# A change to a kernel

A Trainium2 kernel in raw Bass. Each change is traced through the code before it is run; then its result is given, and at the end why.

## The inputs

The reference program's inputs, by name, type and shape:

~~~text
x: float32 [32, 128, 128]
ctx_1024: float32 [32, 128, 128]
L0_attn_Wq: float32 [128, 1024]
L0_attn_Wk: float32 [128, 1024]
L0_attn_Wv: float32 [128, 1024]
L0_attn_Wo: float32 [1024, 128]
L0_attn_betas: float32 [1, 16, 1, 64]
L0_xattn_Wq: float32 [128, 128]
L0_xattn_Wk: float32 [128, 128]
L0_xattn_Wv: float32 [128, 128]
L0_ffn_Wg: float32 [128, 8]
L0_ffn_bg: float32 [8]
L0_ffn_W1: float32 [8, 128, 512]
L0_ffn_b1: float32 [8, 512]
L0_ffn_W2: float32 [8, 512, 128]
L0_ffn_b2: float32 [8, 128]
~~~

## The kernel

This version passes the check below. Parts that the changes do not touch are left out, as marked.

~~~python
from contextlib import ExitStack
import numpy as np
import concourse.bass as bass
from concourse import mybir
F32 = mybir.dt.float32
U32 = mybir.dt.uint32
ALU = mybir.AluOpType
ACT = mybir.ActivationFunctionType
X = mybir.AxisListType.X
P = 128
B = 32
D = 128
H = 16
SEG = 2
L = 64
DK = 64
C = 16
J = L // H
HF = C * DK
BANK = 512
EPS = 1e-5
SM_SCALE = 1.0 / np.sqrt(DK)
E = 8
HID = 512
FT = HID // P
G = 4
NG = B // G
def shape_constants():
    ident = np.eye(P, dtype=np.float32)
    tok = np.arange(P)
    head, seg = (tok % L) // J, tok // L
    same = head[:, None] == head[None, :]
    both = same.astype(np.float32)
    first = (same & (seg[:, None] == 0)).astype(np.float32)
    half = D // 2
    scale_vec = (np.arange(0, D, 2, dtype=np.float32) + np.float32(0.4 * D)) / np.float32(1.4 * D)
    pos = np.arange(P, dtype=np.float32)
    scale = scale_vec[None, :] ** (pos / np.float32(512.0))[:, None]
    freqs = np.float32(1.0) / np.float32(10000.0) ** (np.arange(half, dtype=np.float32) / np.float32(half))
    ang = pos[:, None] * freqs[None, :]
    sin, cos = np.sin(ang), np.cos(ang)
    tabs = []
    for s in (scale, np.float32(1.0) / scale):
        for t in (cos, sin):
            tabs.append(np.repeat(t * s, 2, axis=-1).T)
    diff = pos[None, :] - pos[:, None]
    decay = np.where(diff >= 0, np.float32(0.96875) ** np.maximum(diff, 0), 0.0)
    iota = np.tile(np.arange(E, dtype=np.float32), (P, 1))
    eye_sel = np.zeros((P, E * P), np.float32)
    for e in range(E):
        eye_sel[e, e * P:(e + 1) * P] = 1.0
    cols = [ident, both, first] + tabs + [decay, iota, eye_sel]
    return np.ascontiguousarray(np.concatenate(cols, axis=1).astype(np.float32))
CONST_AT = {}
_at = 0
for _n, _w in (("ident", P), ("both", P), ("first", P), ("qcos", P), ("qsin", P), ("kcos", P), ("ksin", P),
               ("decay", P), ("iota", E), ("eye_sel", E * P)):
    CONST_AT[_n] = (_at, _at + _w)
    _at += _w
NCONST = _at
def run_steps(eng, step, n):
    step(0, 0, True, False)
    step(0, 1, True, True)
    with eng.Fori(1, n // 2) as i:
        step(i, 0, True, True)
        step(i, 1, True, True)
    step(n // 2, 0, False, True)
def is_step(t, *values):
    return isinstance(t, int) and t in values
def norm_act(act, n, ready, sq_ready):
    act.wait_ge(ready, 3)
    act.activation(n["dev"][:, :], n["var"][:, :], ACT.Sqrt).then_inc(sq_ready, 1)
def norm_dve(dve, stats, n, ready, sq_ready):
    mean, var, rstd, tmp = (n[k][:, :] for k in ("mean", "var", "rstd", "tmp"))
# ... lines 75 to 96 left out
def attention_phase(nc, consts, const, r_all, stats, x, Wq, Wk, Wv, Wo, betas, scratch_qv, scratch_v):
    with ExitStack() as ctx:
        def sb(name, shape):
            return ctx.enter_context(nc.sbuf_tensor(name, shape, F32))
        def sem(name):
            return ctx.enter_context(nc.semaphore(name))
        def cst(name):
            return const[:, CONST_AT[name][0]:CONST_AT[name][1]]
        w_k, w_q, w_v = sb("w_k", [P, HF]), sb("w_q", [P, HF]), sb("w_v", [P, HF])
        w_o = sb("w_o", [DK, C, D])
        xT = sb("xT", [P, B + 1, P])
        x_cur = [sb(f"x_cur{i}", [P, P]) for i in range(2)]
# ... lines 109 to 131 left out
        banks = [ctx.enter_context(nc.psum_tensor(f"bank{i}", [P, BANK], F32)) for i in range(8)]
        proj_bank, turn_bank, score_bank, mix_bank = banks[0:2], banks[2:4], banks[4:6], banks[6:8]
        loaded = sem("loaded")
# ... lines 135 to 137 left out
        x_pad, x_staged = sem("x_pad"), sem("x_staged")
# ... lines 139 to 146 left out
        turned, qT_evac, kT_evac = sem("turned"), sem("qT_evac"), sem("kT_evac")
# ... lines 148 to 152 left out
        att_ready, att_evac = sem("att_ready"), sem("att_evac")
        out_ready, res_ready = sem("out_ready"), sem("res_ready")
        NLOAD = 6
        block = ctx.enter_context(nc.Block())
# ... lines 157 to 351 left out
        def _(act):
# ... lines 353 to 357 left out
            def step(half, p, one, two):
# ... lines 359 to 391 left out
                if two:
                    q = 1 - p
                    for f in range(4):
                        act.wait_ge(mem_ready, 4 * u + f + 1)
                        if f == 0 and not (isinstance(t, int) and t <= 2):
                            act.wait_ge(att_ready, 4 * (u - 1))
# ... lines 398 to 499 left out
def retention_phase(nc, const, r_all, stats, ctx_in, Wq, Wk, Wv):
    with ExitStack() as ctx:
        def sb(name, shape):
            return ctx.enter_context(nc.sbuf_tensor(name, shape, F32))
        def sem(name):
            return ctx.enter_context(nc.semaphore(name))
        def cst(name):
            return const[:, CONST_AT[name][0]:CONST_AT[name][1]]
# ... lines 508 to 511 left out
        norm = {n: sb("r_" + n, [P, B]) for n in ("mean", "var", "dev", "rstd", "tmp")}
# ... lines 513 to 520 left out
        names = ("x1t", "cxt", "q", "qr", "k", "kr", "score", "out")
        bank = {n: ctx.enter_context(nc.psum_tensor(f"r_{n}", [P, BANK], F32)) for n in names}
        w_loaded, rot_ready = sem("w_loaded"), sem("rot_ready")
        dev_in, dev_out = sem("dev_in"), sem("dev_out")
# ... lines 525 to 530 left out
        out_done, r_ready, bn_done, stats_done = sem("out_done"), sem("r_ready"), sem("bn_done"), sem("stats_done")
        block = ctx.enter_context(nc.Block())
        @block.sync
        def _(sp):
            sp.dma_start(wq[:, :], Wq).then_inc(w_loaded, 16)
            sp.dma_start(wk[:, :], Wk).then_inc(w_loaded, 16)
            sp.dma_start(wv[:, :], Wv).then_inc(w_loaded, 16)
            def step(half, p, one, two):
                t = 2 * half + p
                if one:
                    if not is_step(t, 0, 1):
                        sp.wait_ge(cx_turned, t - 1)
                    sp.dma_start(cx[p][:, :, :], ctx_in[bass.ds(G * t, G)].rearrange("b p d -> p b d")).then_inc(cx_loaded[p], 16)
            run_steps(sp, step, NG)
        @block.gpsimd
        def _(pool):
            def step(half, p, one, two):
                t = 2 * half + p
                if one:
                    pool.wait_ge(scaled, 4 * t + 2)
                    if not is_step(t, 0, 1):
                        pool.wait_ge(scored, t - 1)
                    pool.tensor_tensor(qh[p][:, :, :], q_cos[:, :, :], q_sin[:, :, :], ALU.add).then_inc(qh_ready, 1)
                    pool.wait_ge(scaled, 4 * t + 4)
                    pool.tensor_tensor(kh[p][:, :, :], k_cos[:, :, :], k_sin[:, :, :], ALU.add).then_inc(kh_ready, 1)
            run_steps(pool, step, NG)
# ... lines 557 to 609 left out
        def _(act):
            norm_act(act, norm, dev_in, dev_out)
            def step(half, p, one, two):
                t = 2 * half + p
                if one:
                    act.wait_ge(cx_turned, t + 1)
                    if not is_step(t, 0):
                        act.wait_ge(v_done, t)
                    act.activation(cxT[:, :, :], bank["cxt"][:, :].rearrange("p (g t) -> p g t", g=G), ACT.Copy).then_inc(cxT_evac, 1)
                    act.wait_ge(x1_turned, t + 1)
                    act.activation(x1T[:, :, :], bank["x1t"][:, :].rearrange("p (g t) -> p g t", g=G), ACT.Copy).then_inc(x1T_evac, 1)
                    act.wait_ge(v_done, t + 1)
                    if not is_step(t, 0, 1):
                        act.wait_ge(out_done, t - 1)
                    act.activation(vh[p][:, :, :], bank["x1t"][:, :].rearrange("p (g t) -> p g t", g=G), ACT.Copy).then_inc(v_evac, 1)
            run_steps(act, step, NG)
# ... lines 626 to 673 left out
def gate_phase(nc, const, r_all, stats, x2T, pick_w, Wg, bg):
    with ExitStack() as ctx:
        def sb(name, shape):
            return ctx.enter_context(nc.sbuf_tensor(name, shape, F32))
        def sem(name):
            return ctx.enter_context(nc.semaphore(name))
        def cst(name):
            return const[:, CONST_AT[name][0]:CONST_AT[name][1]]
        wg, bg_rep = sb("wg", [P, E]), sb("bg_rep", [P, E])
        norm = {n: sb("g_" + n, [P, B]) for n in ("mean", "var", "dev", "rstd", "tmp")}
        x2 = [sb(f"x2_{i}", [P, G, D]) for i in range(2)]
        x2T_cur = [sb(f"x2T_{i}", [P, G, P]) for i in range(2)]
        logits, ex, hot = (sb(n, [P, B, E]) for n in ("logits", "ex", "hot"))
        top, total, inv, index = (sb(n, [P, B]) for n in ("top", "total", "inv", "index"))
        turn = [ctx.enter_context(nc.psum_tensor(f"g_turn{i}", [P, BANK], F32)) for i in range(2)]
        logit_bank = [ctx.enter_context(nc.psum_tensor(f"g_logit{i}", [P, BANK], F32)) for i in range(2)]
        w_loaded, dev_in, dev_out = sem("g_w_loaded"), sem("g_dev_in"), sem("g_dev_out")
        x2_ready, x2_turned, x2T_evac, x2_kept = sem("x2_ready"), sem("x2_turned"), sem("x2T_evac"), sem("x2_kept")
        gated, logit_ready = sem("gated"), sem("logit_ready")
        done, exp_done = sem("gate_done"), sem("gate_exp")
        block = ctx.enter_context(nc.Block())
        @block.sync
        def _(sp):
            sp.dma_start(wg[:, :], Wg).then_inc(w_loaded, 16)
            sp.dma_start(bg_rep[:, :], bg.rearrange("(o e) -> o e", o=1).to_broadcast([P, E])).then_inc(w_loaded, 16)
        @block.tensor
        def _(pe):
            pe.wait_ge(w_loaded, 32)
            def step(half, p, one, two):
                t = 2 * half + p
                u = t - 1
                q = 1 - p
                if one:
                    pe.wait_ge(x2_ready, t + 1)
                    if not is_step(t, 0, 1):
                        pe.wait_ge(x2T_evac, t - 1)
                    for i in range(G):
                        last = pe.transpose(turn[p][:, i * P:(i + 1) * P], x2[p][:, i, :], cst("ident"))
                    last.then_inc(x2_turned, 1)
                if two:
                    pe.wait_ge(x2T_evac, u + 1)
                    if not is_step(t, 1, 2):
                        pe.wait_ge(logit_ready, u - 1)
                    for i in range(G):
                        last = pe.matmul(logit_bank[q][:, i * E:(i + 1) * E], x2T_cur[q][:, i, :], wg[:, :], start=True, stop=True)
                    last.then_inc(gated, 1)
            run_steps(pe, step, NG)
        @block.scalar
        def _(act):
            norm_act(act, norm, dev_in, dev_out)
            def step(half, p, one, two):
                t = 2 * half + p
                if one:
                    act.wait_ge(x2_turned, t + 1)
                    if not is_step(t, 0, 1):
                        act.wait_ge(gated, t - 1)
                        act.wait_ge(x2_kept, 2 * (t - 1))
                    act.activation(x2T_cur[p][:, :, :], turn[p][:, :].rearrange("p (g t) -> p g t", g=G), ACT.Copy).then_inc(x2T_evac, 1)
            run_steps(act, step, NG)
            act.wait_ge(done, 2)
            act.activation(ex[:, :, :], logits[:, :, :], ACT.Exp).then_inc(exp_done, 1)
        @block.gpsimd
        def _(pool):
            def step(half, p, one, two):
                t = 2 * half + p
                if one:
                    pool.wait_ge(x2_ready, t + 1)
                    pool.tensor_copy(r_all[:, bass.ds(G * t, G), :], x2[p][:, :, :]).then_inc(x2_kept, 1)
                    pool.wait_ge(x2T_evac, t + 1)
                    pool.tensor_copy(x2T[:, bass.ds(G * t, G), :], x2T_cur[p][:, :, :]).then_inc(x2_kept, 1)
            run_steps(pool, step, NG)
        @block.vector
        def _(dve):
            norm_dve(dve, stats, norm, dev_in, dev_out)
            dve.wait_ge(w_loaded, 32)
            def step(half, p, one, two):
                t = 2 * half + p
                u = t - 1
                q = 1 - p
                if one:
                    if not is_step(t, 0, 1):
                        dve.wait_ge(x2_turned, t - 1)
                        dve.wait_ge(x2_kept, 2 * (t - 1))
                    for i in range(G):
                        b = G * t + i
                        last = dve.tensor_scalar(x2[p][:, i, :], r_all[:, bass.ds(b, 1), :].rearrange("p o d -> p (o d)"),
                                                 norm["mean"][:, bass.ds(b, 1)], norm["rstd"][:, bass.ds(b, 1)], ALU.subtract, ALU.mult)
                    last.then_inc(x2_ready, 1)
                if two:
                    dve.wait_ge(gated, u + 1)
                    dve.tensor_tensor(logits[:, bass.ds(G * u, G), :], logit_bank[q][:, 0:G * E].rearrange("p (g e) -> p g e", e=E),
                                      bg_rep[:, :].unsqueeze(1).to_broadcast([P, G, E]), ALU.add).then_inc(logit_ready, 1)
            run_steps(dve, step, NG)
            def bc(t):
                return t[:, :].unsqueeze(2).to_broadcast([P, B, E])
# ... lines 769 to 788 left out
            dve.tensor_reduce(index[:, :], hot[:, :, :], X, ALU.min).then_inc(done, 1)
            dve.wait_ge(done, 10)
            dve.tensor_tensor(hot[:, :, :], bc(index), iota, ALU.is_equal).then_inc(done, 1)
            dve.wait_ge(done, 11)
            dve.tensor_tensor(pick_w[:, :, :], hot[:, :, :], bc(top), ALU.mult).then_inc(done, 1)
def dense_phase(nc, x2T, r_all, stats, pick_w, W1, b1, W2, b2, out):
    with ExitStack() as ctx:
        def sb(name, shape):
            return ctx.enter_context(nc.sbuf_tensor(name, shape, F32))
        def sem(name):
            return ctx.enter_context(nc.semaphore(name))
        w1, w2 = sb("w1", [P, E, HID]), sb("w2", [P, E, FT, D])
        b1c, b2r = sb("b1c", [P, E, FT]), sb("b2r", [P, E, D])
        hT = [sb(f"hT{i}", [P, FT, G * P]) for i in range(2)]
        y = sb("y", [P, G, D])
        norm = {n: sb("o_" + n, [P, B]) for n in ("mean", "var", "dev", "rstd", "tmp")}
        o = [sb(f"o_{i}", [P, G, D]) for i in range(2)]
        h_bank = [ctx.enter_context(nc.psum_tensor(f"h_bank{n}", [P, BANK], F32)) for n in range(4)]
        y_bank = [ctx.enter_context(nc.psum_tensor(f"y_bank{n}", [P, BANK], F32)) for n in range(2)]
        loaded, hid, act_done, y_ready, y_added = sem("e_loaded"), sem("hid"), sem("act_done"), sem("y_ready"), sem("y_added")
        y_kept, bn_done, stats_done = sem("y_kept"), sem("e_bn"), sem("e_stats")
        dev_in, dev_out, o_ready = sem("e_dev_in"), sem("e_dev_out"), sem("o_ready")
        stored = [sem(f"stored{i}") for i in range(2)]
        block = ctx.enter_context(nc.Block())
        @block.sync
        def _(sp):
            sp.dma_start(w1[:, :, :], W1.rearrange("e d h -> d e h")).then_inc(loaded, 16)
            sp.dma_start(w2[:, :, :, :], W2.rearrange("e (f p) d -> p e f d", p=P)).then_inc(loaded, 16)
            for e in range(E):
                sp.dma_start(b1c[:, e, :], b1[e:e + 1, :].rearrange("o (f p) -> p (o f)", p=P), allow_slow_non_contiguous=True).then_inc(loaded, 16)
            sp.dma_start(b2r[:, :, :], b2.rearrange("(o e) d -> o e d", o=1).to_broadcast([P, E, D])).then_inc(loaded, 16)
            for g in range(NG):
                sp.wait_ge(o_ready, g + 1)
                sp.dma_start(out[G * g:G * g + G].rearrange("b p d -> p b d"), o[g % 2][:, :, :]).then_inc(stored[g % 2], 16)
            for i in range(2):
                sp.wait_ge(stored[i], 16 * NG // 2)
        @block.tensor
        def _(pe):
            pe.wait_ge(loaded, 16 * (3 + E))
            with pe.Fori(0, NG) as g:
                def second(e):
                    pe.wait_ge(act_done, E * FT * g + FT * (e + 1))
                    if e >= 2:
                        pe.wait_ge(y_added, E * g + e - 1)
                    else:
                        pe.wait_ge(y_added, E * g)
                    for i in range(G):
                        for f in range(FT):
                            last = pe.matmul(y_bank[e % 2][:, i * P:(i + 1) * P], hT[e % 2][:, f, i * P:(i + 1) * P],
                                             w2[:, e, f, :], start=(f == 0), stop=(f == FT - 1))
                    last.then_inc(y_ready, 1)
                for e in range(E):
                    for f in range(FT):
                        pe.wait_ge(act_done, E * FT * g + max(FT * e + f - 3, 0))
                        pe.matmul(h_bank[f][:, :], w1[:, e, f * P:(f + 1) * P],
                                  x2T[:, bass.ds(G * g, G), :].rearrange("p g t -> p (g t)"), start=True, stop=True).then_inc(hid, 1)
                    if e:
                        second(e - 1)
                second(E - 1)
        @block.scalar
        def _(act):
            act.wait_ge(loaded, 16 * (3 + E))
            with act.Fori(0, NG) as g:
                for e in range(E):
                    for f in range(FT):
                        act.wait_ge(hid, E * FT * g + FT * e + f + 1)
                        act.wait_ge(y_ready, E * g + max(e - 1, 0))
                        act.activation(hT[e % 2][:, f, :], h_bank[f][:, :], ACT.Silu, bias=b1c[:, e, f:f + 1]).then_inc(act_done, 1)
            norm_act(act, norm, dev_in, dev_out)
        @block.vector
        def _(dve):
            dve.wait_ge(loaded, 16 * (3 + E))
            with dve.Fori(0, NG) as g:
                for e in range(E):
                    dve.wait_ge(y_ready, E * g + e + 1)
                    for i in range(G):
                        w = pick_w[:, bass.ds(G * g + i, 1), e:e + 1].rearrange("p o c -> p (o c)")
                        xb = r_all[:, bass.ds(G * g + i, 1), :].rearrange("p o d -> p (o d)")
                        last = dve.scalar_tensor_tensor(xb, y_bank[e % 2][:, i * P:(i + 1) * P], w, xb, ALU.mult, ALU.add)
                    last.then_inc(y_added, 1)
                    dve.wait_ge(y_added, E * g + e + 1)
                    for i in range(G):
                        w = pick_w[:, bass.ds(G * g + i, 1), e:e + 1].rearrange("p o c -> p (o c)")
                        xb = r_all[:, bass.ds(G * g + i, 1), :].rearrange("p o d -> p (o d)")
                        last = dve.scalar_tensor_tensor(xb, b2r[:, e, :], w, xb, ALU.mult, ALU.add)
                    last.then_inc(y_kept, 1)
                    dve.wait_ge(y_kept, E * g + e + 1)
                dve.wait_ge(loaded, 16 * (3 + E))
                for i in range(G):
                    last = dve.bn_stats(stats[:, bass.ds(G * g + i, 1), :].rearrange("p o d -> p (o d)"),
                                        r_all[:, bass.ds(G * g + i, 1), :].rearrange("p o d -> p (o d)"))
                last.then_inc(stats_done, 1)
            dve.wait_ge(stats_done, NG)
            norm_dve(dve, stats, norm, dev_in, dev_out)
            for g in range(NG):
                if g >= 2:
                    dve.wait_ge(stored[g % 2], 16 * (g // 2))
                for i in range(G):
                    b = G * g + i
                    last = dve.tensor_scalar(o[g % 2][:, i, :], r_all[:, b, :], norm["mean"][:, b:b + 1], norm["rstd"][:, b:b + 1], ALU.subtract, ALU.mult)
                last.then_inc(o_ready, 1)
def build(nc, x, context, Wq, Wk, Wv, Wo, betas, xWq, xWk, xWv, Wg, bg, W1, b1, W2, b2, consts, out):
    with ExitStack() as ctx:
        const = ctx.enter_context(nc.sbuf_tensor("const", [P, NCONST], F32))
        r_all = ctx.enter_context(nc.sbuf_tensor("r_all", [P, B, D], F32))
        stats = ctx.enter_context(nc.sbuf_tensor("stats", [P, B, 6], F32))
        scratch_qv = nc.dram_tensor("scratch_qv", (B, P, C, 3 * DK), F32, kind="Internal").ap()
        scratch_v = nc.dram_tensor("scratch_v", (B, P, C, DK), F32, kind="Internal").ap()
        attention_phase(nc, consts, const, r_all, stats, x, Wq, Wk, Wv, Wo, betas, scratch_qv, scratch_v)
        retention_phase(nc, const, r_all, stats, context, xWq, xWk, xWv)
        x2T = ctx.enter_context(nc.sbuf_tensor("x2T", [P, B, P], F32))
        pick_w = ctx.enter_context(nc.sbuf_tensor("pick_w", [P, B, E], F32))
        gate_phase(nc, const, r_all, stats, x2T, pick_w, Wg, bg)
        dense_phase(nc, x2T, r_all, stats, pick_w, W1, b1, W2, b2, out)
_NAMES = ["x", "ctx_1024", "L0_attn_Wq", "L0_attn_Wk", "L0_attn_Wv", "L0_attn_Wo", "L0_attn_betas",
          "L0_xattn_Wq", "L0_xattn_Wk", "L0_xattn_Wv", "L0_ffn_Wg", "L0_ffn_bg", "L0_ffn_W1", "L0_ffn_b1",
          "L0_ffn_W2", "L0_ffn_b2"]
def kernel(**inputs):
# ... lines 907 to 912 left out
    for name in _NAMES:
        a = _np.ascontiguousarray(inputs[name])
        arrays[f"in_{name}_dram"] = a
        args.append(nc.dram_tensor(f"in_{name}_dram", a.shape, _mybir.dt.from_np(a.dtype), kind="ExternalInput").ap())
    a = shape_constants()
    arrays["in_consts_dram"] = a
    args.append(nc.dram_tensor("in_consts_dram", a.shape, _mybir.dt.from_np(a.dtype), kind="ExternalInput").ap())
    args.append(nc.dram_tensor("out_0_dram", (B, P, D), F32, kind="ExternalOutput").ap())
# ... lines 921 to 924 left out
~~~

## The check

Each version is built for the chip and then run in the instruction-level simulator with its race detector on. The run must end, and the outputs must be finite and agree with the reference within bounds. A version can fail by a data race, a semaphore race, a deadlock, NaN or inf, wrong values, a read of memory that it has not written, or a refusal by the build. The simulator fills memory that was never written with NaN and refuses most reads of bytes that still belong to an earlier tile.

## Change 1, to the kernel above

~~~diff
--- before.py
+++ after.py
@@ -25,6 +25,7 @@
 FT = HID // P
 G = 4
 NG = B // G
+NT = B + E - 1
 def shape_constants():
     ident = np.eye(P, dtype=np.float32)
     tok = np.arange(P)
@@ -45,26 +46,34 @@
             tabs.append(np.repeat(t * s, 2, axis=-1).T)
     diff = pos[None, :] - pos[:, None]
     decay = np.where(diff >= 0, np.float32(0.96875) ** np.maximum(diff, 0), 0.0)
-    iota = np.tile(np.arange(E, dtype=np.float32), (P, 1))
-    eye_sel = np.zeros((P, E * P), np.float32)
-    for e in range(E):
-        eye_sel[e, e * P:(e + 1) * P] = 1.0
-    cols = [ident, both, first] + tabs + [decay, iota, eye_sel]
+    def row(values):
+        return np.tile(np.asarray(values, np.float32).reshape(1, -1), (P, 1))
+    iota = row(np.arange(E))
+    below = (tok[:, None] < tok[None, :]).astype(np.float32)
+    ones = np.ones((P, P), np.float32)
+    upto = row(np.arange(E)[None, :] <= np.arange(E)[:, None])
+    tile_at = row(np.arange(NT))
+    full = row(P * np.arange(B))
+    cols = [ident, both, first] + tabs + [decay, iota, below, ones, upto, tile_at, full]
     return np.ascontiguousarray(np.concatenate(cols, axis=1).astype(np.float32))
 CONST_AT = {}
 _at = 0
 for _n, _w in (("ident", P), ("both", P), ("first", P), ("qcos", P), ("qsin", P), ("kcos", P), ("ksin", P),
-               ("decay", P), ("iota", E), ("eye_sel", E * P)):
+               ("decay", P), ("iota", E), ("below", P), ("ones", P), ("upto", E * E),
+               ("tile_at", NT), ("full", B)):
     CONST_AT[_n] = (_at, _at + _w)
     _at += _w
 NCONST = _at
-def run_steps(eng, step, n):
-    step(0, 0, True, False)
-    step(0, 1, True, True)
-    with eng.Fori(1, n // 2) as i:
+def run_steps(eng, step, n, peeled=1):
+    for i in range(peeled):
+        step(i, 0, True, i > 0)
+        step(i, 1, True, True)
+    with eng.Fori(peeled, n // 2) as i:
         step(i, 0, True, True)
         step(i, 1, True, True)
-    step(n // 2, 0, False, True)
+    if n % 2:
+        step(n // 2, 0, True, True)
+    step(n // 2, n % 2, False, True)
 def is_step(t, *values):
     return isinstance(t, int) and t in values
 def norm_act(act, n, ready, sq_ready):
@@ -393,8 +402,6 @@
                     q = 1 - p
                     for f in range(4):
                         act.wait_ge(mem_ready, 4 * u + f + 1)
-                        if f == 0 and not (isinstance(t, int) and t <= 2):
-                            act.wait_ge(att_ready, 4 * (u - 1))
                         act.activation(lhs[q][DK:, :, 4 * f:4 * f + 4, :],
                                        mix_bank[f % 2][DK:, :].rearrange("p (n h k) -> p n h k", n=SEG, h=4), ACT.Copy).then_inc(mem_evac, 1)
                 if one:
@@ -497,7 +504,7 @@
                     dve.wait_ge(sq_summed, t + 1)
                     dve.reciprocal(sq_rec[:, :], sq_sum[:, :]).then_inc(sq_inv, 1)
             run_steps(dve, step, B)
-def retention_phase(nc, const, r_all, stats, ctx_in, Wq, Wk, Wv):
+def retention_phase(nc, const, r_all, stats, ctx_in, Wq, Wk, Wv, preload):
     with ExitStack() as ctx:
         def sb(name, shape):
             return ctx.enter_context(nc.sbuf_tensor(name, shape, F32))
@@ -518,9 +525,11 @@
         kh = [sb(f"kh{i}", [P, G, P]) for i in range(2)]
         vh = [sb(f"vh{i}", [P, G, D]) for i in range(2)]
         sc = sb("sc", [P, G, P])
+        zero = sb("zero", [P, D])
         names = ("x1t", "cxt", "q", "qr", "k", "kr", "score", "out")
         bank = {n: ctx.enter_context(nc.psum_tensor(f"r_{n}", [P, BANK], F32)) for n in names}
         w_loaded, rot_ready = sem("w_loaded"), sem("rot_ready")
+        zeroed, preloaded = sem("zeroed"), sem("preloaded")
         dev_in, dev_out = sem("dev_in"), sem("dev_out")
         cx_loaded = [sem(f"cx_loaded{i}") for i in range(2)]
         x1_ready, x1_turned, x1T_evac = sem("x1_ready"), sem("x1_turned"), sem("x1T_evac")
@@ -542,8 +551,15 @@
                         sp.wait_ge(cx_turned, t - 1)
                     sp.dma_start(cx[p][:, :, :], ctx_in[bass.ds(G * t, G)].rearrange("b p d -> p b d")).then_inc(cx_loaded[p], 16)
             run_steps(sp, step, NG)
+            sp.wait_ge(zeroed, 1)
+            for target, source in preload:
+                if source is None:
+                    source = zero[:, :].unsqueeze(1).to_broadcast([P, NT, D])
+                sp.dma_start(target, source).then_inc(preloaded, 16)
+            sp.wait_ge(preloaded, 16 * len(preload))
         @block.gpsimd
         def _(pool):
+            pool.memset(zero[:, :], 0.0).then_inc(zeroed, 1)
             def step(half, p, one, two):
                 t = 2 * half + p
                 if one:
@@ -671,7 +687,7 @@
                         dve.bn_stats(stats[:, bass.ds(G * u + i, 1), :].rearrange("p o d -> p (o d)"),
                                      r_all[:, bass.ds(G * u + i, 1), :].rearrange("p o d -> p (o d)"))
             run_steps(dve, step, NG)
-def gate_phase(nc, const, r_all, stats, x2T, pick_w, Wg, bg):
+def gate_phase(nc, const, r_all, stats, top, place, tile_expert, w1b, Wg, bg, b1, sorted_x):
     with ExitStack() as ctx:
         def sb(name, shape):
             return ctx.enter_context(nc.sbuf_tensor(name, shape, F32))
@@ -682,23 +698,35 @@
         wg, bg_rep = sb("wg", [P, E]), sb("bg_rep", [P, E])
         norm = {n: sb("g_" + n, [P, B]) for n in ("mean", "var", "dev", "rstd", "tmp")}
         x2 = [sb(f"x2_{i}", [P, G, D]) for i in range(2)]
-        x2T_cur = [sb(f"x2T_{i}", [P, G, P]) for i in range(2)]
+        x2T = [sb(f"x2T_{i}", [P, G, P]) for i in range(2)]
         logits, ex, hot = (sb(n, [P, B, E]) for n in ("logits", "ex", "hot"))
-        top, total, inv, index = (sb(n, [P, B]) for n in ("top", "total", "inv", "index"))
+        total, inv, index = (sb(n, [P, B]) for n in ("total", "inv", "index"))
+        b1_rows = sb("b1_rows", [E * FT, P])
+        count, upto_batch = sb("count", [P, B, E]), [sb(f"upto_batch{i}", [P, B, E]) for i in range(2)]
+        is_full, tiles, by_expert = sb("is_full", [P, E, B]), sb("tiles", [P, E]), sb("by_expert", [P, E, E])
+        tile_end, tile_start = sb("tile_end", [P, E]), sb("tile_start", [P, E])
+        after, expert_f = sb("after", [P, NT, E - 1]), sb("expert_f", [P, NT])
+        row_of, place_f = sb("row_of", [P, B, E]), sb("place_f", [P, B])
+        b1_bank = ctx.enter_context(nc.psum_tensor("b1_bank", [P, BANK], F32))
+        rank_bank = ctx.enter_context(nc.psum_tensor("rank_bank", [P, 2, B, E], F32))
         turn = [ctx.enter_context(nc.psum_tensor(f"g_turn{i}", [P, BANK], F32)) for i in range(2)]
         logit_bank = [ctx.enter_context(nc.psum_tensor(f"g_logit{i}", [P, BANK], F32)) for i in range(2)]
         w_loaded, dev_in, dev_out = sem("g_w_loaded"), sem("g_dev_in"), sem("g_dev_out")
         x2_ready, x2_turned, x2T_evac, x2_kept = sem("x2_ready"), sem("x2_turned"), sem("x2T_evac"), sem("x2_kept")
         gated, logit_ready = sem("gated"), sem("logit_ready")
         done, exp_done = sem("gate_done"), sem("gate_exp")
+        b1_turned, b1_kept = sem("b1_turned"), sem("b1_kept")
+        hot_ready, ranked, placed, scattered = sem("hot_ready"), sem("ranked"), sem("placed"), sem("scattered")
         block = ctx.enter_context(nc.Block())
         @block.sync
         def _(sp):
             sp.dma_start(wg[:, :], Wg).then_inc(w_loaded, 16)
             sp.dma_start(bg_rep[:, :], bg.rearrange("(o e) -> o e", o=1).to_broadcast([P, E])).then_inc(w_loaded, 16)
+            sp.dma_start(b1_rows[:, :], b1.rearrange("e (f p) -> (e f) p", p=P)).then_inc(w_loaded, 16)
         @block.tensor
         def _(pe):
-            pe.wait_ge(w_loaded, 32)
+            pe.wait_ge(w_loaded, 48)
+            pe.transpose(b1_bank[:, 0:E * FT], b1_rows[:, :], cst("ident")[0:E * FT, 0:E * FT]).then_inc(b1_turned, 1)
             def step(half, p, one, two):
                 t = 2 * half + p
                 u = t - 1
@@ -712,12 +740,14 @@
                     last.then_inc(x2_turned, 1)
                 if two:
                     pe.wait_ge(x2T_evac, u + 1)
-                    if not is_step(t, 1, 2):
-                        pe.wait_ge(logit_ready, u - 1)
                     for i in range(G):
-                        last = pe.matmul(logit_bank[q][:, i * E:(i + 1) * E], x2T_cur[q][:, i, :], wg[:, :], start=True, stop=True)
+                        last = pe.matmul(logit_bank[q][:, i * E:(i + 1) * E], x2T[q][:, i, :], wg[:, :], start=True, stop=True)
                     last.then_inc(gated, 1)
             run_steps(pe, step, NG)
+            pe.wait_ge(hot_ready, 1)
+            flat = hot[:, :, :].rearrange("p b e -> p (b e)")
+            pe.matmul(rank_bank[:, 0, :, :].rearrange("p b e -> p (b e)"), cst("below"), flat, start=True, stop=True)
+            pe.matmul(rank_bank[:, 1, :, :].rearrange("p b e -> p (b e)"), cst("ones"), flat, start=True, stop=True).then_inc(ranked, 1)
         @block.scalar
         def _(act):
             norm_act(act, norm, dev_in, dev_out)
@@ -727,8 +757,7 @@
                     act.wait_ge(x2_turned, t + 1)
                     if not is_step(t, 0, 1):
                         act.wait_ge(gated, t - 1)
-                        act.wait_ge(x2_kept, 2 * (t - 1))
-                    act.activation(x2T_cur[p][:, :, :], turn[p][:, :].rearrange("p (g t) -> p g t", g=G), ACT.Copy).then_inc(x2T_evac, 1)
+                    act.activation(x2T[p][:, :, :], turn[p][:, :].rearrange("p (g t) -> p g t", g=G), ACT.Copy).then_inc(x2T_evac, 1)
             run_steps(act, step, NG)
             act.wait_ge(done, 2)
             act.activation(ex[:, :, :], logits[:, :, :], ACT.Exp).then_inc(exp_done, 1)
@@ -739,13 +768,19 @@
                 if one:
                     pool.wait_ge(x2_ready, t + 1)
                     pool.tensor_copy(r_all[:, bass.ds(G * t, G), :], x2[p][:, :, :]).then_inc(x2_kept, 1)
-                    pool.wait_ge(x2T_evac, t + 1)
-                    pool.tensor_copy(x2T[:, bass.ds(G * t, G), :], x2T_cur[p][:, :, :]).then_inc(x2_kept, 1)
             run_steps(pool, step, NG)
+            pool.wait_ge(x2_kept, NG)
+            pool.wait_ge(placed, 1)
+            for b in range(B):
+                pool.indirect_dma_start(sorted_x, bass.IndirectOffsetOnAxis(ap=place[:, b:b + 1], axis=0),
+                                        r_all[:, b, :], None).then_inc(scattered, 16)
+            pool.wait_ge(scattered, 16 * B)
         @block.vector
         def _(dve):
             norm_dve(dve, stats, norm, dev_in, dev_out)
-            dve.wait_ge(w_loaded, 32)
+            dve.wait_ge(w_loaded, 48)
+            dve.wait_ge(b1_turned, 1)
+            dve.tensor_copy(w1b[:, :, HID:], b1_bank[:, 0:E * FT].rearrange("p (e f) -> p e f", f=FT)).then_inc(b1_kept, 1)
             def step(half, p, one, two):
                 t = 2 * half + p
                 u = t - 1
@@ -753,7 +788,7 @@
                 if one:
                     if not is_step(t, 0, 1):
                         dve.wait_ge(x2_turned, t - 1)
-                        dve.wait_ge(x2_kept, 2 * (t - 1))
+                        dve.wait_ge(x2_kept, t - 1)
                     for i in range(G):
                         b = G * t + i
                         last = dve.tensor_scalar(x2[p][:, i, :], r_all[:, bass.ds(b, 1), :].rearrange("p o d -> p (o d)"),
@@ -788,95 +823,212 @@
             dve.wait_ge(done, 9)
             dve.tensor_reduce(index[:, :], hot[:, :, :], X, ALU.min).then_inc(done, 1)
             dve.wait_ge(done, 10)
-            dve.tensor_tensor(hot[:, :, :], bc(index), iota, ALU.is_equal).then_inc(done, 1)
-            dve.wait_ge(done, 11)
-            dve.tensor_tensor(pick_w[:, :, :], hot[:, :, :], bc(top), ALU.mult).then_inc(done, 1)
-def dense_phase(nc, x2T, r_all, stats, pick_w, W1, b1, W2, b2, out):
+            dve.tensor_tensor(hot[:, :, :], bc(index), iota, ALU.is_equal).then_inc(hot_ready, 1)
+            dve.wait_ge(ranked, 1)
+            dve.tensor_copy(count[:, :, :], rank_bank[:, 1, :, :])
+            dve.tensor_copy(upto_batch[0][:, :, :], rank_bank[:, 1, :, :]).then_inc(done, 1)
+            n, shift, cur = 11, 1, 0
+            while shift < B:
+                a, z = upto_batch[cur], upto_batch[1 - cur]
+                dve.wait_ge(done, n)
+                dve.tensor_copy(z[:, 0:shift, :], a[:, 0:shift, :])
+                dve.tensor_tensor(z[:, shift:, :], a[:, shift:, :], a[:, 0:B - shift, :], ALU.add).then_inc(done, 1)
+                n, shift, cur = n + 1, 2 * shift, 1 - cur
+            upto, spare = upto_batch[cur], upto_batch[1 - cur]
+            dve.wait_ge(done, n)
+            dve.tensor_tensor(is_full[:, :, :], upto[:, B - 1, :].unsqueeze(2).to_broadcast([P, E, B]),
+                              cst("full").unsqueeze(1).to_broadcast([P, E, B]), ALU.is_gt).then_inc(done, 1)
+            dve.tensor_tensor(spare[:, :, :], upto[:, :, :], count[:, :, :], ALU.subtract).then_inc(done, 1)
+            dve.wait_ge(done, n + 1)
+            dve.tensor_reduce(tiles[:, :], is_full[:, :, :], X, ALU.add).then_inc(done, 1)
+            dve.wait_ge(done, n + 2)
+            dve.tensor_tensor(row_of[:, :, :], spare[:, :, :], rank_bank[:, 0, :, :], ALU.add).then_inc(done, 1)
+            dve.wait_ge(done, n + 3)
+            dve.tensor_tensor(by_expert[:, :, :], tiles[:, :].unsqueeze(1).to_broadcast([P, E, E]),
+                              cst("upto").rearrange("p (e f) -> p e f", f=E), ALU.mult).then_inc(done, 1)
+            dve.wait_ge(done, n + 5)
+            dve.tensor_reduce(tile_end[:, :], by_expert[:, :, :], X, ALU.add).then_inc(done, 1)
+            dve.wait_ge(done, n + 6)
+            dve.tensor_tensor(tile_start[:, :], tile_end[:, :], tiles[:, :], ALU.subtract).then_inc(done, 1)
+            dve.tensor_tensor(after[:, :, :], cst("tile_at").unsqueeze(2).to_broadcast([P, NT, E - 1]),
+                              tile_end[:, 0:E - 1].unsqueeze(1).to_broadcast([P, NT, E - 1]), ALU.is_ge).then_inc(done, 1)
+            dve.wait_ge(done, n + 7)
+            dve.scalar_tensor_tensor(row_of[:, :, :], tile_start[:, :].unsqueeze(1).to_broadcast([P, B, E]), float(P),
+                                     row_of[:, :, :], ALU.mult, ALU.add).then_inc(done, 1)
+            dve.wait_ge(done, n + 8)
+            dve.tensor_reduce(expert_f[:, :], after[:, :, :], X, ALU.add).then_inc(done, 1)
+            dve.wait_ge(done, n + 9)
+            dve.tensor_tensor(row_of[:, :, :], row_of[:, :, :], hot[:, :, :], ALU.mult).then_inc(done, 1)
+            dve.wait_ge(done, n + 11)
+            dve.tensor_reduce(place_f[:, :], row_of[:, :, :], X, ALU.add).then_inc(done, 1)
+            dve.tensor_copy(tile_expert[:, :], expert_f[:, :])
+            dve.wait_ge(done, n + 12)
+            dve.tensor_copy(place[:, :], place_f[:, :]).then_inc(placed, 1)
+def expert_phase(nc, const, w1b, w2, b2r, tile_expert, sorted_x, sorted_y):
     with ExitStack() as ctx:
         def sb(name, shape):
             return ctx.enter_context(nc.sbuf_tensor(name, shape, F32))
         def sem(name):
             return ctx.enter_context(nc.semaphore(name))
-        w1, w2 = sb("w1", [P, E, HID]), sb("w2", [P, E, FT, D])
-        b1c, b2r = sb("b1c", [P, E, FT]), sb("b2r", [P, E, D])
-        hT = [sb(f"hT{i}", [P, FT, G * P]) for i in range(2)]
-        y = sb("y", [P, G, D])
+        def two(name, shape):
+            return [sb(f"{name}{i}", shape) for i in range(2)]
+        def banks(name):
+            return [ctx.enter_context(nc.psum_tensor(f"{name}{i}", [P, BANK], F32)) for i in range(2)]
+        ident = const[:, CONST_AT["ident"][0]:CONST_AT["ident"][1]]
+        xs = sb("xs", [P, NT + 1, D])
+        x_cur, xT, w1_cur = two("e_x", [P, D]), two("e_xT", [P, P]), two("w1_cur", [P, HID + FT])
+        hT, y = two("hT", [P, FT, P]), two("y", [P, D])
+        turn_bank, y_bank = banks("e_turn"), banks("y_bank")
+        h_bank = [banks("h_bank_a"), banks("h_bank_b")]
+        cuts = (0, 3, 12, 24, NT)
+        x_loaded = [sem(f"xs_loaded{i}") for i in range(len(cuts) - 1)]
+        pad_done, x_staged, turned, xT_evac = sem("pad_done"), sem("e_x_staged"), sem("e_turned"), sem("e_xT_evac")
+        w1_staged, hid, hid_done = sem("w1_staged"), sem("hid"), sem("hid_done")
+        y_done, y_added = sem("y_done"), sem("y_added")
+        stored = [sem(f"y_stored{i}") for i in range(2)]
+        block = ctx.enter_context(nc.Block())
+        def expert_of(eng, t):
+            return eng.value_load(tile_expert[0:1, bass.ds(t, 1)], min_val=0, max_val=E - 1)
+        @block.sync
+        def _(sp):
+            rows = sorted_x.rearrange("(t p) d -> p t d", p=P)
+            for i, ready in enumerate(x_loaded):
+                a, z = cuts[i], cuts[i + 1]
+                sp.dma_start(xs[:, a:z, :], rows[:, a:z, :]).then_inc(ready, 16)
+            out_rows = sorted_y.rearrange("(t p) d -> p t d", p=P)
+            def step(half, p, one, two):
+                if two:
+                    u, q = 2 * half + p - 1, 1 - p
+                    sp.wait_ge(y_added, u + 1)
+                    sp.dma_start(out_rows[:, bass.ds(u, 1), :].rearrange("p o d -> p (o d)"), y[q][:, :]).then_inc(stored[q], 16)
+            run_steps(sp, step, NT)
+            sp.wait_ge(stored[0], 16 * ((NT + 1) // 2))
+            sp.wait_ge(stored[1], 16 * (NT // 2))
+        @block.gpsimd
+        def _(pool):
+            def stage(t, p):
+                if not is_step(t, 0, 1):
+                    pool.wait_ge(turned, t - 1)
+                pool.tensor_copy(x_cur[p][:, :], xs[:, bass.ds(t, 1), :].rearrange("p o d -> p (o d)")).then_inc(x_staged, 1)
+            pool.memset(xs[:, NT:NT + 1, :], 0.0).then_inc(pad_done, 1)
+            pool.wait_ge(pad_done, 1)
+            for ready in x_loaded:
+                pool.wait_ge(ready, 16)
+            stage(0, 0)
+            def step(half, p, one, two):
+                if one:
+                    stage(2 * half + p + 1, 1 - p)
+            run_steps(pool, step, NT)
+        @block.tensor
+        def _(pe):
+            def turn(t, p):
+                pe.wait_ge(x_staged, t + 1)
+                if not is_step(t, 0, 1):
+                    pe.wait_ge(xT_evac, t - 1)
+                pe.transpose(turn_bank[p][:, 0:P], x_cur[p][:, :], ident).then_inc(turned, 1)
+            turn(0, 0)
+            def step(half, p, one, two):
+                t = 2 * half + p
+                u, q = t - 1, 1 - p
+                if one:
+                    pe.wait_ge(w1_staged, t + 1)
+                    pe.wait_ge(xT_evac, t + 1)
+                    if not is_step(t, 0, 1):
+                        pe.wait_ge(hid_done, FT * (t - 1))
+                    for part in range(2):
+                        for f in range(FT // 2 * part, FT // 2 * (part + 1)):
+                            last = pe.matmul(h_bank[p][part][:, f * P:(f + 1) * P], w1_cur[p][:, f * P:(f + 1) * P], xT[p][:, :],
+                                             start=True, stop=True)
+                        last.then_inc(hid, 1)
+                    turn(t + 1, 1 - p)
+                if two:
+                    e = expert_of(pe, u)
+                    pe.wait_ge(hid_done, FT * (u + 1))
+                    for f in range(FT):
+                        last = pe.matmul(y_bank[q][:, 0:D], hT[q][:, f, :],
+                                         w2[:, bass.ds(e, 1), f, :].rearrange("p o d -> p (o d)"),
+                                         start=(f == 0), stop=(f == FT - 1))
+                    last.then_inc(y_done, 1)
+            run_steps(pe, step, NT)
+        @block.scalar
+        def _(act):
+            def step(half, p, one, two):
+                t = 2 * half + p
+                if one:
+                    for f in range(FT):
+                        part = f // (FT // 2)
+                        if f % (FT // 2) == 0:
+                            act.wait_ge(hid, 2 * t + part + 1)
+                        if f == 0 and not is_step(t, 0, 1):
+                            act.wait_ge(y_done, t - 1)
+                        act.activation(hT[p][:, f, :], h_bank[p][part][:, f * P:(f + 1) * P], ACT.Silu,
+                                       bias=w1_cur[p][:, HID + f:HID + f + 1]).then_inc(hid_done, 1)
+            run_steps(act, step, NT)
+        @block.vector
+        def _(dve):
+            def stage(t, p):
+                e = expert_of(dve, t)
+                if not is_step(t, 0, 1):
+                    dve.wait_ge(hid_done, FT * (t - 1))
+                dve.tensor_copy(w1_cur[p][:, :], w1b[:, bass.ds(e, 1), :].rearrange("p o d -> p (o d)")).then_inc(w1_staged, 1)
+            def evac(t, p):
+                dve.wait_ge(turned, t + 1)
+                dve.tensor_copy(xT[p][:, :], turn_bank[p][:, 0:P]).then_inc(xT_evac, 1)
+            stage(0, 0)
+            evac(0, 0)
+            def step(half, p, one, two):
+                t = 2 * half + p
+                u, q = t - 1, 1 - p
+                if one:
+                    if not is_step(t, NT - 1):
+                        stage(t + 1, 1 - p)
+                    evac(t + 1, 1 - p)
+                if two:
+                    e = expert_of(dve, u)
+                    dve.wait_ge(y_done, u + 1)
+                    if not is_step(t, 1, 2):
+                        dve.wait_ge(stored[q], 16 * (half if p == 1 else half - 1))
+                    dve.tensor_tensor(y[q][:, :], y_bank[q][:, 0:D], b2r[:, bass.ds(e, 1), :].rearrange("p o d -> p (o d)"),
+                                      ALU.add).then_inc(y_added, 1)
+            run_steps(dve, step, NT, peeled=2)
+def finish_phase(nc, r_all, stats, top, place, sorted_y, out):
+    with ExitStack() as ctx:
+        def sb(name, shape):
+            return ctx.enter_context(nc.sbuf_tensor(name, shape, F32))
+        def sem(name):
+            return ctx.enter_context(nc.semaphore(name))
+        y_tok = sb("y_tok", [P, B, D])
         norm = {n: sb("o_" + n, [P, B]) for n in ("mean", "var", "dev", "rstd", "tmp")}
         o = [sb(f"o_{i}", [P, G, D]) for i in range(2)]
-        h_bank = [ctx.enter_context(nc.psum_tensor(f"h_bank{n}", [P, BANK], F32)) for n in range(4)]
-        y_bank = [ctx.enter_context(nc.psum_tensor(f"y_bank{n}", [P, BANK], F32)) for n in range(2)]
-        loaded, hid, act_done, y_ready, y_added = sem("e_loaded"), sem("hid"), sem("act_done"), sem("y_ready"), sem("y_added")
-        y_kept, bn_done, stats_done = sem("y_kept"), sem("e_bn"), sem("e_stats")
-        dev_in, dev_out, o_ready = sem("e_dev_in"), sem("e_dev_out"), sem("o_ready")
-        stored = [sem(f"stored{i}") for i in range(2)]
+        gathered = [sem(f"gathered{g}") for g in range(NG)]
+        added, stats_done, dev_in, dev_out, o_ready = sem("f_added"), sem("f_stats"), sem("f_dev_in"), sem("f_dev_out"), sem("o_ready")
+        stored = [sem(f"o_stored{i}") for i in range(2)]
         block = ctx.enter_context(nc.Block())
+        @block.gpsimd
+        def _(pool):
+            for b in range(B):
+                pool.indirect_dma_start(y_tok[:, b, :], None, sorted_y,
+                                        bass.IndirectOffsetOnAxis(ap=place[:, b:b + 1], axis=0)).then_inc(gathered[b // G], 16)
         @block.sync
         def _(sp):
-            sp.dma_start(w1[:, :, :], W1.rearrange("e d h -> d e h")).then_inc(loaded, 16)
-            sp.dma_start(w2[:, :, :, :], W2.rearrange("e (f p) d -> p e f d", p=P)).then_inc(loaded, 16)
-            for e in range(E):
-                sp.dma_start(b1c[:, e, :], b1[e:e + 1, :].rearrange("o (f p) -> p (o f)", p=P), allow_slow_non_contiguous=True).then_inc(loaded, 16)
-            sp.dma_start(b2r[:, :, :], b2.rearrange("(o e) d -> o e d", o=1).to_broadcast([P, E, D])).then_inc(loaded, 16)
             for g in range(NG):
                 sp.wait_ge(o_ready, g + 1)
                 sp.dma_start(out[G * g:G * g + G].rearrange("b p d -> p b d"), o[g % 2][:, :, :]).then_inc(stored[g % 2], 16)
             for i in range(2):
                 sp.wait_ge(stored[i], 16 * NG // 2)
-        @block.tensor
-        def _(pe):
-            pe.wait_ge(loaded, 16 * (3 + E))
-            with pe.Fori(0, NG) as g:
-                def second(e):
-                    pe.wait_ge(act_done, E * FT * g + FT * (e + 1))
-                    if e >= 2:
-                        pe.wait_ge(y_added, E * g + e - 1)
-                    else:
-                        pe.wait_ge(y_added, E * g)
-                    for i in range(G):
-                        for f in range(FT):
-                            last = pe.matmul(y_bank[e % 2][:, i * P:(i + 1) * P], hT[e % 2][:, f, i * P:(i + 1) * P],
-                                             w2[:, e, f, :], start=(f == 0), stop=(f == FT - 1))
-                    last.then_inc(y_ready, 1)
-                for e in range(E):
-                    for f in range(FT):
-                        pe.wait_ge(act_done, E * FT * g + max(FT * e + f - 3, 0))
-                        pe.matmul(h_bank[f][:, :], w1[:, e, f * P:(f + 1) * P],
-                                  x2T[:, bass.ds(G * g, G), :].rearrange("p g t -> p (g t)"), start=True, stop=True).then_inc(hid, 1)
-                    if e:
-                        second(e - 1)
-                second(E - 1)
         @block.scalar
         def _(act):
-            act.wait_ge(loaded, 16 * (3 + E))
-            with act.Fori(0, NG) as g:
-                for e in range(E):
-                    for f in range(FT):
-                        act.wait_ge(hid, E * FT * g + FT * e + f + 1)
-                        act.wait_ge(y_ready, E * g + max(e - 1, 0))
-                        act.activation(hT[e % 2][:, f, :], h_bank[f][:, :], ACT.Silu, bias=b1c[:, e, f:f + 1]).then_inc(act_done, 1)
             norm_act(act, norm, dev_in, dev_out)
         @block.vector
         def _(dve):
-            dve.wait_ge(loaded, 16 * (3 + E))
-            with dve.Fori(0, NG) as g:
-                for e in range(E):
-                    dve.wait_ge(y_ready, E * g + e + 1)
-                    for i in range(G):
-                        w = pick_w[:, bass.ds(G * g + i, 1), e:e + 1].rearrange("p o c -> p (o c)")
-                        xb = r_all[:, bass.ds(G * g + i, 1), :].rearrange("p o d -> p (o d)")
-                        last = dve.scalar_tensor_tensor(xb, y_bank[e % 2][:, i * P:(i + 1) * P], w, xb, ALU.mult, ALU.add)
-                    last.then_inc(y_added, 1)
-                    dve.wait_ge(y_added, E * g + e + 1)
-                    for i in range(G):
-                        w = pick_w[:, bass.ds(G * g + i, 1), e:e + 1].rearrange("p o c -> p (o c)")
-                        xb = r_all[:, bass.ds(G * g + i, 1), :].rearrange("p o d -> p (o d)")
-                        last = dve.scalar_tensor_tensor(xb, b2r[:, e, :], w, xb, ALU.mult, ALU.add)
-                    last.then_inc(y_kept, 1)
-                    dve.wait_ge(y_kept, E * g + e + 1)
-                dve.wait_ge(loaded, 16 * (3 + E))
-                for i in range(G):
-                    last = dve.bn_stats(stats[:, bass.ds(G * g + i, 1), :].rearrange("p o d -> p (o d)"),
-                                        r_all[:, bass.ds(G * g + i, 1), :].rearrange("p o d -> p (o d)"))
+            for g in range(NG):
+                dve.wait_ge(gathered[g], 16 * G)
+                for b in range(G * g, G * g + G):
+                    last = dve.scalar_tensor_tensor(r_all[:, b, :], y_tok[:, b, :], top[:, b:b + 1], r_all[:, b, :], ALU.mult, ALU.add)
+                last.then_inc(added, 1)
+                dve.wait_ge(added, g + 1)
+                for b in range(G * g, G * g + G):
+                    last = dve.bn_stats(stats[:, b, :], r_all[:, b, :])
                 last.then_inc(stats_done, 1)
             dve.wait_ge(stats_done, NG)
             norm_dve(dve, stats, norm, dev_in, dev_out)
@@ -885,7 +1037,8 @@
                     dve.wait_ge(stored[g % 2], 16 * (g // 2))
                 for i in range(G):
                     b = G * g + i
-                    last = dve.tensor_scalar(o[g % 2][:, i, :], r_all[:, b, :], norm["mean"][:, b:b + 1], norm["rstd"][:, b:b + 1], ALU.subtract, ALU.mult)
+                    last = dve.tensor_scalar(o[g % 2][:, i, :], r_all[:, b, :], norm["mean"][:, b:b + 1], norm["rstd"][:, b:b + 1],
+                                             ALU.subtract, ALU.mult)
                 last.then_inc(o_ready, 1)
 def build(nc, x, context, Wq, Wk, Wv, Wo, betas, xWq, xWk, xWv, Wg, bg, W1, b1, W2, b2, consts, out):
     with ExitStack() as ctx:
@@ -894,12 +1047,23 @@
         stats = ctx.enter_context(nc.sbuf_tensor("stats", [P, B, 6], F32))
         scratch_qv = nc.dram_tensor("scratch_qv", (B, P, C, 3 * DK), F32, kind="Internal").ap()
         scratch_v = nc.dram_tensor("scratch_v", (B, P, C, DK), F32, kind="Internal").ap()
+        sorted_x = nc.dram_tensor("sorted_x", (NT * P, D), F32, kind="Internal").ap()
+        sorted_y = nc.dram_tensor("sorted_y", (NT * P, D), F32, kind="Internal").ap()
         attention_phase(nc, consts, const, r_all, stats, x, Wq, Wk, Wv, Wo, betas, scratch_qv, scratch_v)
-        retention_phase(nc, const, r_all, stats, context, xWq, xWk, xWv)
-        x2T = ctx.enter_context(nc.sbuf_tensor("x2T", [P, B, P], F32))
-        pick_w = ctx.enter_context(nc.sbuf_tensor("pick_w", [P, B, E], F32))
-        gate_phase(nc, const, r_all, stats, x2T, pick_w, Wg, bg)
-        dense_phase(nc, x2T, r_all, stats, pick_w, W1, b1, W2, b2, out)
+        w1b = ctx.enter_context(nc.sbuf_tensor("w1b", [P, E, HID + FT], F32))
+        w2 = ctx.enter_context(nc.sbuf_tensor("w2", [P, E, FT, D], F32))
+        b2r = ctx.enter_context(nc.sbuf_tensor("b2r", [P, E, D], F32))
+        top = ctx.enter_context(nc.sbuf_tensor("top", [P, B], F32))
+        place = ctx.enter_context(nc.sbuf_tensor("place", [P, B], U32))
+        tile_expert = ctx.enter_context(nc.sbuf_tensor("tile_expert", [P, NT], U32))
+        preload = ((sorted_x.rearrange("(t p) d -> p t d", p=P), None),
+                   (w1b[:, :, 0:HID], W1.rearrange("e d h -> d e h")),
+                   (w2[:, :, :, :], W2.rearrange("e (f p) d -> p e f d", p=P)),
+                   (b2r[:, :, :], b2.rearrange("(o e) d -> o e d", o=1).to_broadcast([P, E, D])))
+        retention_phase(nc, const, r_all, stats, context, xWq, xWk, xWv, preload)
+        gate_phase(nc, const, r_all, stats, top, place, tile_expert, w1b, Wg, bg, b1, sorted_x)
+        expert_phase(nc, const, w1b, w2, b2r, tile_expert, sorted_x, sorted_y)
+        finish_phase(nc, r_all, stats, top, place, sorted_y, out)
 _NAMES = ["x", "ctx_1024", "L0_attn_Wq", "L0_attn_Wk", "L0_attn_Wv", "L0_attn_Wo", "L0_attn_betas",
           "L0_xattn_Wq", "L0_xattn_Wk", "L0_xattn_Wv", "L0_ffn_Wg", "L0_ffn_bg", "L0_ffn_W1", "L0_ffn_b1",
           "L0_ffn_W2", "L0_ffn_b2"]
~~~

### Trace

1. The hunks in order.
 - Constants: `NT = 39`. `eye_sel` goes; `below`, `ones`, `upto`, `tile_at`, `full` come.
 - `run_steps` gains `peeled` and an odd tail.
 - Attention: ScalarE loses `att_ready` before writing `lhs[q][DK:]`.
 - Retention: `zero`, `zeroed`, `preloaded`, and DMAs into `sorted_x`, `w1b`, `w2`, `b2r`.
 - Gate: `x2T` pair, `b1_bank`, `rank_bank`, a longer `done` chain, a scatter. `logit_ready` wait removed; `x2_kept` counts once per step.
 - `dense_phase` is replaced by `expert_phase` (8 PSUM banks) and `finish_phase` (gather, weighted add, norm).
 - `build`: new resident tensors and two DRAM tensors.

2. `run_steps` with n=8: t=0, 1, loop 2..7, then `step(4, 0, False, True)`, u=7, as before. With n=39: t=0, 1, loop i=1..18 giving 2..37, then `step(19, 0, True, True)` at t=38, then `step(19, 1, False, True)` at t=39, u=38, q=0. With `peeled=2`, t=2 and t=3 become integers and the second part is skipped only at t=0. Every tile is handled once.

3. Attention. Does anything else protect `lhs[q]` at u from the attention matmul of u-2? ScalarE still waits `mem_ready, 4 * u + f + 1`, a TensorE increment. The Trainium skill's page "TensorE: Matmul & The Clock Gate" states that matmuls complete in program order. If the u-2 attention matmuls are issued before the u memory matmuls, the removed wait was redundant. The TensorE lines are left out, so this is likely but not closed.

4. Constants: 1024 columns through `decay`, then 8+128+128+64+39+32 = 399, total 1423 on both sides of the table. The order in `cols` matches `CONST_AT`. `upto` row e holds f<=e. A use of `eye_sel` in a left-out line cannot be seen.

5. Preload. SP waits `zeroed, 1`, raised by the Pool memset of `zero`, and then `preloaded` 64 for four DMAs: all complete. The resident tensors take about 60 KB per partition, and the expert phase adds `xs` at 20480 B plus small buffers. No tight sum. `w1b[:, :, HID:]` is written later by VectorE, in columns disjoint from the DMA.

6. Gate, removed `logit_ready`. TensorE at step t writes `logit_bank[q]` for u=t-1; the last reader is the add of t-3, made in VectorE step t-2. TensorE has waited `x2_ready, t + 1`, raised in VectorE step t, after that add. At t=8 the first part is absent, but the t=7 wait for 8 follows VectorE step 6, whose add was u=5 = 7-2. The tail is covered as well.

7. Gate, other waits. `x2_kept, t - 1` means the Pool copies through t-2: the correct slot. The `x2T[p]` write waits `gated, t - 1`; its only reader is now TensorE. The b1 transpose takes [32,128] to [128,32] with a 32x32 identity. `rank_bank` is 2*32*8*4 = 2048 B, one bank, with two non-accumulating matmuls on disjoint columns. Banks used: 1+1+2+2 = 6.

8. The `done` chain. `index` makes 10; the copy makes 11; five shifts make 16, n=16. Then `is_full` 17, `spare` 18, `tiles` 19, `row_of` 20, `by_expert` 21, `tile_end` 22, `tile_start` 23, `after` 24, scaled `row_of` 25, `expert_f` 26, masked `row_of` 27, `place_f` 28. The waits 17, 18, 19, 21, 22, 23, 24, 25, 27, 28 each cover the operands read next. Tile total is at most 32+7=39, and the tile expert is at most 7, inside `max_val`.

9. Scatter and gather. Pool waits `x2_kept, NG` and `placed, 1`; places are unique; `scattered` reaches 512. Each `gathered[g]` gets four DMAs and the wait is 64, the full count.

10. Expert, buffers with explicit waits. `x_cur` is guarded by `turned`, `turn_bank` by `xT_evac`, `h_bank[p]` by `hid_done, FT * (t - 1)`, `hT[p]` by `y_done, t - 1`, and `w1_cur` by `hid_done`. `xT[1 - p]` is overwritten after turn(t+1), issued behind the step t-1 hidden matmuls that read it. `y[q]` at t=39: `stored[0]` at 16*19=304, the 19 earlier even stores. These agree.

11. Is `y_bank[q]` free when TensorE writes it? The second part waits only `hid_done, FT * (u + 1)`, a ScalarE increment; TensorE never waits `y_added`. An indirect order must come through `w1_staged` or `xT_evac`. At step t TensorE waits both at t+1, that is stage(t) and evac(t), made in the first part of VectorE step t-1, after the second part of step t-2, which adds tile t-3. The bank written holds tile u-2 = t-3. Middle trip t=20: the write for u=19 needs add 17, made in VectorE step 18; stage(20) in step 19 follows it. Covered. Trip t=38: u=37 needs add 35, made in step 36; stage(38) is in step 37. Covered.

12. Final trip t=39 has `one=False`, so neither wait is made. TensorE writes `y_bank[0]` for u=38 and needs add 36, made in the second part of VectorE step 37. Its newest VectorE knowledge is stage(38) and evac(38), issued in step 37 before that add. Of VectorE's semaphores `turn(39, 1)` waits only `xT_evac, 38`, older still.

13. Does `hid_done, 156` bring the order? ScalarE at t=38 waits `hid` 77 and 78 and `y_done, 37`, all from TensorE. Pool's stage(39) waits `turned, 38`, also TensorE. The add of 36 raises `y_added` to 37, awaited only by SP. VectorE's later `xT_evac` 40 is awaited by nobody. VectorE may still sit at `stored[0]`, 16*18, before add 36 while TensorE passes. So the read of `y_bank[0][:, 0:D]` for tile 36 and the `start=True` write for tile 38 are unordered, in one bank.

14. Finish phase: r_all, `top`, `place` persist from the gate; `added` and `stats_done` order the statistics. Nothing else is open there.

15. Weighing: the odd-tail step leaves a PSUM write after read with no ordering edge on any schedule, though in time the add would probably come first. A detector that goes by semaphore edges should report it. The attention wait is a weaker suspicion. The forecast is a data race on `y_bank[0]` at the last tile.

Verdict before the run: it fails with a data race (chance of passing: 32 in 100).

### Result

The version failed with a data race.

~~~text
PsumBankConflict: PSUM bank conflict (core 0): PE WRITE(y_bank0) and the earlier DVE READ(y_bank0) both use PSUM bank 2, partitions 0-31, and nothing orders them: the earlier instruction is DVE instruction #1103 and engine PE is only synchronized with DVE instructions through #1102.
Prior Instruction I-3687 : DVE TensorTensor out=[dt.float32@y0_set:[[128, 128], [1, 128]]] in=[dt.float32@y_bank0_set:[[512, 128], [1, 128]], dt.float32@b2r_set:R[DVE_tmp_3692][[1024, 128], [1, 128]]] op=AluOpType.add  update:S[y_added]++1
Current Instruction I-3354 :  PE Matmult out=[dt.float32@y_bank0_set:[[512, 128], [1, 128]]] in=[dt.float32@w2_set:R[PE_tmp_3352][[4096, 128], [1, 128]], dt.float32@hT0_set:[[512, 128], [1, 128]]] start_tensor_calc=True stop_tensor_calc=False tile_size=(128, 128) tile_position=(0, 0) 
~~~

## Trying a fix

Steps 12 and 13 found it: PE's `start=True` write of `y_bank0` is the t=39 matmul for u=38; DVE #1103 fits the add of tile 36, and #1102 the `evac` before it. TensorE needs `y_added` at `u - 1`, which the add itself raises.

~~~diff
--- before.py
+++ after.py
@@ -945,4 +945,6 @@
                     e = expert_of(pe, u)
                     pe.wait_ge(hid_done, FT * (u + 1))
+                    if not is_step(t, 1, 2):
+                        pe.wait_ge(y_added, u - 1)
                     for f in range(FT):
                         last = pe.matmul(y_bank[q][:, 0:D], hT[q][:, f, :],
~~~

At t=39 the wait is for 37, the count that the add of tile 36 brings, so the bank's last read is ordered first. No cycle appears: that add needs only `y_done` 37 and older stores. VectorE alone raises `y_added`, in order, so a second waiter adds no semaphore race. At t=2 the loop waits for 0. What remains is the finish phase, which the failure may have hidden; passing is likely. Chance of passing: 88 in 100.

The patched version passed the check.

The run confirms the missing edge in the simulator; the patched version was not run on a chip. The patch cures the fault. For t=3 to 38 the new wait repeats the order that `w1_staged` and `xT_evac` already give, so no needed overlap goes; a wait at the drain call alone would do. "needs only `y_done` 37 and older stores" is too narrow: VectorE first waits `hid_done` 148 and `turned` 39.

## Why change 1 failed

Before the change `dense_phase` made TensorE wait `y_added` explicitly before reusing a `y_bank`; the new phase left that order to waits inside `if one:`.

The deciding rule is in the Trainium skill's "PSUM — Partial Sum Buffer": a TensorE write and a VectorE read of one bank and quadrant at once raise a collision error, with wrong read data. A chip is exposed, since VectorE can be held at `stored[q]` while TensorE goes on.

The trace in hindsight. The forecast before the first run was right, and for the right cause. Steps 12 and 13 decided it, and both hold.

Step 3 rested on left-out TensorE lines. The patched version still lacks that `att_ready` wait, and its pass shows only that the checker found another order; it settles nothing about the chip. For steps 6 to 10 and for the finish phase, too, the pass gives simulator agreement only.

To carry over. When a software-pipelined loop guards a PSUM bank only through waits placed in the stage that the drain step skips, trace that last step separately and name the semaphore that orders its write after the previous reader of the bank.
